# A change to a kernel

A Trainium2 kernel in raw Bass. Each change is traced through the code before it is run; then its result is given, and at the end why.

## The inputs

From the reference program:

~~~python
kernel_name = 'mk_gnn_preln_d2_gnn_r64_59b6d0'
~~~

The reference program's inputs, by name, type and shape:

~~~text
x: float32 [100000, 64]
src: int32 [50000]
dst: int32 [50000]
edge_attr_32: float32 [50000, 32]
L0_gnn_u: float32 [16, 1]
L0_gnn_W1: float32 [97, 128]
L0_gnn_b1: float32 [128]
L0_gnn_W2: float32 [128, 64]
L0_gnn_b2: float32 [64]
L1_gnn_W: float32 [64, 64]
L1_gnn_b: float32 [64]
~~~

## The kernel

This version passes the check below. Parts that the changes do not touch are left out, as marked.

~~~python
from contextlib import ExitStack
import concourse.bass as bass
from concourse import mybir
F32 = mybir.dt.float32
I32 = mybir.dt.int32
U32 = mybir.dt.uint32
U8 = mybir.dt.uint8
BF16 = mybir.dt.bfloat16
F16 = mybir.dt.float16
ALU = mybir.AluOpType
ACT = mybir.ActivationFunctionType
AX = mybir.AxisListType
P = 128
N = 100000
E = 50000
FE = 32
D = 64
HID = 128
EPS = 1e-5
COLS = 512
POS = P * COLS
BT = 4
BLK = BT * P
BLOCKS = -(-E // BLK)
PAIRS = BLOCKS // 2
STEP = 1024
UNIT = 128
PER = 8
WP = 112
CONST = (126, 127)
AHEAD = 1
REC = 66
KEY = 64
ROW = 4 * REC
GROUPS = 800
SPAN = 12
LAST = BLOCKS * PER
PAD = GROUPS * UNIT
DUMMY = STEP
ROWS = BLOCKS * STEP + DUMMY
HALF_E = E // 2
LOW = 15
SPLIT = 507 * P
LOW_TOP = SPLIT + 255
HIGH_ADD = 2 ** 16 + 256 - SPLIT
BIG = 3.4028e38
XRING = 8
HRING = 2
LEAD = 4
SP_LOADS = (6, 4)
RRING = 4
WRING = 4
ORING = 3
TAIL = 12
SRC_REC, SRC_WIN, SRC_HOT, SRC_EXP, SRC_ADD, SRC_PUT = 1, 3, 5, 6, 7, 9
DST_TAKE, DST_CONV, DST_REC, DST_WIN, DST_HOT, DST_EXP, DST_ADD, DST_PUT = 1, 2, 3, 6, 8, 9, 10, 12
assert BLOCKS % 2 == 0 and N <= BLOCKS * STEP and PAD % STEP == 0
assert HALF_E < 2 ** LOW and LOW_TOP < 255 * 256 and PAD + HIGH_ADD < 2 ** 17
assert BT * REC <= DUMMY // P * D
assert HRING * STEP <= SPAN * GROUPS // 2
def valid(n):
    return 0 <= n < BLOCKS
def build(nc, x, src, dst, edge_attr, u, W1, b1, W2, b2, W, b, src_keys, dst_keys, src_cols, dst_cols, dst_lines, out):
    T = nc.dram_tensor("node_table", [ROWS, D], F32).ap()
    rows_src = nc.dram_tensor("rows_src", [3, POS], F32).ap()
    rows_dst = nc.dram_tensor("rows_dst", [1, POS], F32).ap()
    recs = [nc.dram_tensor(f"records{s}", [(BLOCKS + 1) * BLK, REC], F32).ap() for s in range(2)]
    with ExitStack() as ctx:
        def sb(name, shape, dt=F32):
            return ctx.enter_context(nc.sbuf_tensor(name, shape, dt))
        def ps(name, shape):
            return ctx.enter_context(nc.psum_tensor(name, shape, F32))
        def sem(name):
            return ctx.enter_context(nc.semaphore(name))
        def several(name, k):
            return [sem(f"{name}_{b_}") for b_ in range(k)]
        def two(name):
            return several(name, 2)
        ident = sb("ident", [P, P])
        one = sb("one", [P, P])
        pos_i = sb("pos_i", [P, COLS], I32)
        pos_f = sb("pos_f", [P, COLS])
# ... lines 83 to 159 left out
        wrong1 = sb("wrong1", [P, 1])
        fast = sb("fast", [1, 1], I32)
        xa = [sb(f"xa{b_}", [P, BT, D]) for b_ in range(XRING)]
# ... lines 163 to 172 left out
        win = [sb(f"win{b_}", [P, 8, REC]) for b_ in range(WRING)]
# ... lines 174 to 179 left out
        mv = [sb(f"mv{b_}", [P, BT, 2]) for b_ in range(2)]
        sd = [sb(f"sd{b_}", [P, BT]) for b_ in range(2)]
        rstd = [sb(f"rstd{b_}", [P, BT]) for b_ in range(2)]
        nmr = [sb(f"nmr{b_}", [P, BT]) for b_ in range(2)]
        hn = [sb(f"hn{b_}", [P, BT, D]) for b_ in range(2)]
# ... lines 185 to 189 left out
        p_m = [ps(f"p_m{b_}", [P, BLK]) for b_ in range(2)]
# ... lines 191 to 213 left out
        s_base = sem("starts_summed")
        s_wrong = sem("wrong_counted")
        s_wsum = sem("wrong_summed")
        s_fast = sem("choice_made")
        table_ok = sem("table_ok")
        s_tail = sem("tail_filled")
        s_tt = two("to_turn")
        s_pt = two("pe_turned")
        s_pw = sem("pe_weights")
        s_flip = sem("flips_counted")
        s_keys = sem("keys_made")
        s_gi = sem("gather_indices_ready")
        s_col = sem("sorted_columns_copied")
        s_row = sem("rows_ready")
        s_rw = sem("rows_written")
        s_wts = sem("weights_ready")
        pool_blocks = sem("pool_blocks")
        pe_blocks = sem("pe_blocks")
        sp_steps = sem("sp_steps")
        s_r0 = sem("r0_ready")
        s_preset = sem("windows_preset")
        s_preset1 = sem("dst_onehots_preset")
        s_start = sem("src_starts_ready")
        gathered = several("gathered", XRING)
        rows_in = two("rows_in")
        scaled, turned, scanned, feats_ok = sem("scaled"), sem("turned"), sem("scanned"), sem("feats_ok")
        z_ok, hid_ok, m_ok = sem("z_ok"), sem("hid_ok"), sem("m_ok")
        copied, keyed = sem("records_copied"), sem("keys_copied")
        rec_out = several("rec_out", RRING)
        win_in = several("win_in", WRING)
        hot_ok, expanded, added = sem("hot_ok"), sem("expanded"), sem("added")
        d_in = [two(f"dense_in{s}") for s in range(2)]
        d_out = [several(f"dense_out{s}", ORING) for s in range(2)]
        tail_in, tail_out = sem("tail_rows_in"), sem("tail_rows_out")
        stat_ok, var_ok, sd_ok, rstd_ok = sem("stat_ok"), sem("var_ok"), sem("sd_ok"), sem("rstd_ok")
        h_ok, ht_ok, hts_ok = sem("h_ok"), sem("ht_ok"), sem("hts_ok")
        g_dense_in, g_dense_ok, g_dense_out = two("g_dense_in"), two("g_dense_ok"), two("g_dense_out")
        g_row_in, g_row_ok, g_sent = two("g_row_in"), two("g_row_ok"), two("g_sent")
        g_pad, g_dst_in, g_rows_stored = sem("g_pad"), sem("g_dst_in"), sem("g_rows_stored")
        g_edge, g_source, g_x = sem("g_edge"), sem("g_source"), sem("g_x")
        g_bits, g_high, g_row = sem("g_bits"), sem("g_high"), sem("g_row")
        g_stat, g_var, g_sd, g_rstd = sem("g_stat"), sem("g_var"), sem("g_sd"), sem("g_rstd")
        g_norm, g_h, g_ht, g_c = sem("g_norm"), sem("g_h"), sem("g_ht"), sem("g_c")
        g_agg, g_carry, g_y, g_rec, g_stored = sem("g_agg"), sem("g_carry"), sem("g_y"), sem("g_rec"), sem("g_stored")
        turn_from, moves = [], 9 * 10 // 2
        for k in range(10, 17):
            turn_from.append(moves % 2)
            moves += 1 + (k - 9)
            turn_from.append(moves % 2)
            moves += 9
# ... lines 264 to 266 left out
        def as_row(c):
            return c.rearrange("(a n) -> a n", a=1)
        def as_rows(c):
            return c.rearrange("(p j) -> p j", j=COLS)
        def win_count(k):
            return sum(16 * PER for j in range(k % WRING, k + 1, WRING))
        def delta(k):
            side, n = divmod(k, BLOCKS)
            return p_d[side][n % len(p_d[side])][:, 0:BT * D].rearrange("p (t d) -> p t d", d=D)
        tail_rows = [ka, kb, ha, hb, tm, td, nodef, gidx_f, dn_f, ds_f, ends, sign_out]
        assert len(tail_rows) == TAIL and TAIL % 2 == 0
        ringed = (PAIRS, PAIRS - TAIL // 2)
        def tail_of(m):
            return tail_rows[m - (BLOCKS - TAIL)][:, :]
        def tail_block(table, m):
            return table[STEP * m:STEP * (m + 1), :].rearrange("(p s) d -> p (s d)", p=P)
        def rows_of(table, k):
            return table[STEP * 2 * k:STEP * (2 * k + 2), :].rearrange("(b p t) d -> p b (t d)", b=2, p=P)
        def looped_rows(table, m):
            return table[bass.ds(STEP * m, STEP), :].rearrange("(q p t) d -> p q (t d)", p=P, t=2)
        def buf_rows(tile, b_=0):
            return tile[:, b_, :].rearrange("p (q r) -> p q r", q=4)
        rec_bytes = [recs[s].rearrange("e r -> (e r)").bitcast(U8) for s in range(2)]
        def window_rows(side, at):
            return rec_bytes[side][bass.ds(at, WP * ROW)].rearrange("(p b) -> p b", b=ROW)
        def rec_rows(side, n):
            return recs[side][BLK * n:BLK * (n + 1), :].rearrange("(p t) r -> p (t r)", t=BT)
        @block.sync
        def _(sp):
# ... lines 296 to 316 left out
            for t in (T, out):
                sp.dma_start(t[BLOCKS * STEP:ROWS, :].rearrange("(p c) d -> p (c d)", p=P), pad_rec[:, :]).then_inc(s_tail, 16)
            def store_row(r, tile, nth):
                sp.wait_ge(s_row, nth)
                sp.dma_start(as_rows(rows_src[r]), tile[:, :]).then_inc(s_rw, 16)
# ... lines 322 to 325 left out
            def windows(side, m):
                g = BLOCKS * side + m
                starts = start_row[side][0:1, PER * m:PER * m + SP_LOADS[side]]
                _, at = nc.values_load_multi_w_load_instructions(starts, engines=[mybir.EngineType.SP], min_val=0, max_val=E * ROW,
                                                                 skip_runtime_bounds_check_because="each start is a count of rows, lowered to its limit on the chip")
                for n in range(AHEAD + 1) if m == 0 else [min(m + AHEAD, BLOCKS - 1)]:
                    stored = BLOCKS * side + n
                    sp.wait_ge(rec_out[stored % RRING], 16 * (stored // RRING + 1))
                if side == 1 or m == BLOCKS - 1:
                    sp.wait_ge(expanded, g - WRING + 1)
                for q in range(SP_LOADS[side]):
                    sp.dma_start(win[g % WRING][0:WP, q, :].bitcast(U8), window_rows(side, at[q])).then_inc(win_in[g % WRING], 16)
            def load_dense(side, k, table):
                if k >= 2 or side == 1:
                    sp.wait_ge(added, BLOCKS * side + max(2 * k - 2, 0))
                sp.dma_start(din[k % 2][:, :, :], rows_of(table, k)).then_inc(d_in[side][k % 2], 16)
            def store_dense(side, k, table):
                sp.wait_ge(added, BLOCKS * side + 2 * k + 2)
                sp.dma_start(rows_of(table, k), dout[k % ORING][:, :, :]).then_inc(d_out[side][k % ORING], 16)
# ... lines 345 to 347 left out
            for n in range(BLOCKS + SRC_PUT + 2):
                if n == SRC_WIN:
                    sp.wait_ge(s_preset, WRING)
                    sp.wait_ge(s_tail, 64)
                    sp.wait_ge(s_start, 1)
# ... lines 353 to 365 left out
                def store_tail(m):
                    sp.wait_ge(added, BLOCKS + m + 1)
                    sp.dma_start(tail_block(out, m), tail_of(m)).then_inc(tail_out, 16)
# ... lines 369 to 381 left out
                def dense(side, table, to):
                    def step(n):
                        sp.dma_start(buf_rows(din[0]), looped_rows(table, n)).then_inc(g_dense_in[side], 16)
                        sp.wait_ge(g_dense_ok[side], n + 1)
                        sp.dma_start(looped_rows(to, n), buf_rows(dout[0])).then_inc(g_dense_out[side], 16)
                        sp.wait_ge(g_dense_out[side], 16 * (n + 1))
                        sp.sem_inc(sp_steps, 1)
                    with nc.sync.Fori(0, BLOCKS - 1) as n:
                        step(n)
                    step(BLOCKS - 1)
                def load_records(side):
                    with nc.sync.Fori(0, BLOCKS) as n:
                        sp.dma_start(rec[0][:, :, 0:D], recs[side][bass.ds(BLK * n, BLK), 0:D].rearrange("(p t) d -> p t d", t=BT)).then_inc(g_row_in[side], 16)
                        sp.wait_ge(g_sent[side], 16 * BT * (n + 1))
                        sp.sem_inc(sp_steps, 1)
# ... lines 397 to 414 left out
        def _(pool):
            g = nc.gpsimd
            step = [0]
            def link(ins):
                step[0] += 1
                ins.then_inc(s_pool, 1)
                pool.wait_ge(s_pool, step[0])
# ... lines 422 to 428 left out
            pool.wait_ge(s_numbers, 1)
            g.iota(limit_i[:, :], [[BLK, GROUPS // PER], [0, PER]], base=(AHEAD + 1) * BLK - 2 * WP, channel_multiplier=0).then_inc(s_numbers, 1)
            pool.wait_ge(s_numbers, 2)
            g.iota(node_of_i[:, :], [[1, STEP]], base=0, channel_multiplier=0).then_inc(s_numbers, 1)
            pool.wait_ge(s_numbers, 3)
            pool.wait_ge(s_keys, 1)
# ... lines 435 to 457 left out
            def gather_attr(n):
                behind = n - LEAD
                for t in range(BT):
                    if t == 0 and n >= XRING:
                        pool.wait_ge(turned, n - XRING + 1)
                    if t == 1 and valid(behind):
                        pool.wait_ge(feats_ok, behind + 1)
                    elif t == 2 and valid(behind - SRC_ADD):
                        pool.wait_ge(added, behind - SRC_ADD + 1)
                    elif t == 3 and valid(behind - SRC_HOT):
                        pool.wait_ge(hot_ok, behind - SRC_HOT + 1)
                    g.indirect_dma_start(
                        out=xa[n % XRING][:, t, 0:FE], out_offset=None, in_=edge_attr,
                        in_offset=bass.IndirectOffsetOnAxis(ap=gi[0][:, BT * n + t:BT * n + t + 1], axis=0)).then_inc(gathered[n % XRING], 16)
            def gather_x(n):
                k = BLOCKS + n
                behind = n - LEAD
                if n < XRING:
                    pool.wait_ge(turned, k - XRING + 1)
                for t in range(BT):
                    if t == 0 and valid(behind):
                        pool.wait_ge(var_ok, behind + 1)
                    elif t == 1 and valid(behind - DST_HOT):
                        pool.wait_ge(hot_ok, BLOCKS + behind - DST_HOT + 1)
                    elif t == 2 and valid(behind):
                        pool.wait_ge(h_ok, behind + 1)
                    elif t == 3 and valid(behind - DST_ADD):
                        pool.wait_ge(added, BLOCKS + behind - DST_ADD + 1)
                    g.indirect_dma_start(
                        out=xa[k % XRING][:, t, :], out_offset=None, in_=T,
                        in_offset=bass.IndirectOffsetOnAxis(ap=gi[1][:, BT * n + t:BT * n + t + 1], axis=0)).then_inc(gathered[k % XRING], 16)
            pool.wait_ge(s_gi, 1)
            for n in range(BLOCKS):
                gather_attr(n)
            for b_ in range(XRING):
                pool.wait_ge(gathered[b_], 16 * BT * len(range(b_, BLOCKS, XRING)))
            pool.wait_ge(s_base, 2)
            for r, t in enumerate(hot1):
                g.tensor_copy(t[96:P, :, :], ident[96:P, CONST[1]:CONST[1] + 1].unsqueeze(2).to_broadcast([P - 96, PER, UNIT])).then_inc(s_preset1, 1)
                pool.wait_ge(s_preset1, r + 1)
            pool.wait_ge(s_fast, 1)
# ... lines 499 to 504 left out
                def scatter(side, table):
                    with g.Fori(0, BLOCKS) as n:
                        pool.wait_ge(g_row_ok[side], n + 1)
                        pool.sem_inc(pool_blocks, 1)
                        for t in range(BT):
                            g.indirect_dma_start(
                                out=table, out_offset=bass.IndirectOffsetOnAxis(ap=stage_i[:, t:t + 1], axis=0),
                                in_=whole[:, t, :], in_offset=None, compute_op=ALU.add).then_inc(g_sent[side], 16)
                    pool.wait_ge(g_sent[side], 16 * BT * BLOCKS)
# ... lines 514 to 529 left out
        def _(act):
            s = nc.scalar
            def count_below(plane):
                for k in range(SPAN):
                    last = s.activation(sign_out[:, :], plane[:, :], ACT.Sign, bias=bound[:, k:k + 1], scale=-1.0,
                                        accum_out=signs[:, k:k + 1])
                    last.then_inc(s_signs, 1)
                    signs_n[0] += 1
                    if k < SPAN - 1:
                        act.wait_ge(s_signs, signs_n[0])
# ... lines 540 to 566 left out
            for r, t in enumerate(win):
                s.copy(t[96:P, :, 0:D], added_rows[96:P, :].unsqueeze(1).to_broadcast([P - 96, PER, D])).then_inc(s_preset, 1)
                act.wait_ge(s_preset, r + 1)
            def upper_windows(side, m):
                g = BLOCKS * side + m
                starts = start_row[side][0:1, PER * m + SP_LOADS[side]:PER * (m + 1)]
                _, at = nc.values_load_multi_w_load_instructions(starts, engines=[mybir.EngineType.Activation], min_val=0, max_val=E * ROW,
                                                                 skip_runtime_bounds_check_because="each start is a count of rows, lowered to its limit on the chip")
                for n in range(AHEAD + 1) if m == 0 else [min(m + AHEAD, BLOCKS - 1)]:
                    stored = BLOCKS * side + n
                    act.wait_ge(rec_out[stored % RRING], 16 * (stored // RRING + 1))
                if side == 1 and m < WRING or m >= BLOCKS - DST_WIN:
                    act.wait_ge(expanded, g - WRING + 1)
                for q in range(PER - SP_LOADS[side]):
                    s.dma_start(win[g % WRING][0:WP, SP_LOADS[side] + q, :].bitcast(U8), window_rows(side, at[q])).then_inc(win_in[g % WRING], 16)
            def load_rows(k):
                act.wait_ge(feats_ok, 2 * k - 2)
                for r in range(3):
                    s.dma_start(c_rows[k % 2][FE * r:FE * (r + 1), :], rows_src[r, 2 * BLK * k:2 * BLK * (k + 1)].partition_broadcast(FE)).then_inc(rows_in[k % 2], 16)
            def hidden(n):
                act.wait_ge(z_ok, n + 1)
                s.activation(hid[n % 2][:, :].rearrange("p (t n) -> p n t", n=P), p_z[n % 2][:, :].rearrange("p (n t) -> p n t", t=BT),
                             ACT.Relu, bias=bias_z[:, :]).then_inc(hid_ok, 1)
            def record(side, n):
                k = BLOCKS * side + n
                act.wait_ge(m_ok, k + 1)
                keys = s.copy(rec[k % RRING][:, :, KEY], rn[side][:, BT * n:BT * (n + 1)])
                if side == 0:
                    keys.then_inc(keyed, 1)
                else:
                    s.copy(rec[k % RRING][:, :, 0:D], delta(k)).then_inc(copied, 1)
            def store_rec(side, n):
                k = BLOCKS * side + n
                if side == 0:
                    act.wait_ge(keyed, k + 1)
                act.wait_ge(copied, k + 1)
                s.dma_start(rec_rows(side, n), rec[k % RRING][:, :, :].rearrange("p t r -> p (t r)")).then_inc(rec_out[k % RRING], 16)
            def from_columns(to, of):
                return s.copy(to[:, :].rearrange("c (n t) -> c t n", t=BT), of[:, :].rearrange("c (t n) -> c t n", n=P))
# ... lines 606 to 633 left out
            def deviation(n):
                act.wait_ge(var_ok, n + 1)
                s.activation(sd[n % 2][:, :], mv[n % 2][:, :, 1], ACT.Sqrt, bias=eps_t[:, :]).then_inc(sd_ok, 1)
            def take_turned(n):
                act.wait_ge(ht_ok, n + 1)
                s.activation(agg[n % 2][:, :], p_g[n % 2][:, 0:2 * P], ACT.Relu).then_inc(hts_ok, 1)
# ... lines 640 to 651 left out
            with act.Else():
                with s.Fori(0, BLOCKS) as n:
                    act.wait_ge(g_var, n + 1)
                    s.activation(sd[0][:, :], mv[0][:, :, 1], ACT.Sqrt, bias=eps_t[:, :]).then_inc(g_sd, 1)
                    act.wait_ge(g_norm, n + 1)
                    for t in range(BT):
# ... lines 658 to 661 left out
        def _(dve):
            step = [0]
            v = nc.vector
            def link(ins):
                step[0] += 1
                ins.then_inc(s_v, 1)
                dve.wait_ge(s_v, step[0])
# ... lines 669 to 676 left out
            def halves_first():
                link(v.tensor_scalar(half_a[:, :].rearrange("p (q n) -> p q n", n=P), flip[:, 6:7, :].to_broadcast([P, BT, P]), -0.5, 0.5, ALU.mult, ALU.add))
            def row_of_empty():
                dve.wait_ge(s_w, 192)
                link(v.scalar_tensor_tensor(bias_z[:, :], w1u[:, :], u_s[:, 0:1], b1_s[:, :], ALU.mult, ALU.add))
                v.tensor_scalar(r0[:, :], bias_z[:, :].to_broadcast([P, P]), 0.0, None, ALU.max).then_inc(s_r0, 1)
                v.tensor_scalar(relub[:, :], b_bc[:, :], 0.0, None, ALU.max)
            def weights_turned():
                dve.wait_ge(s_pw, 1)
                v.tensor_scalar(c_neg[:, :], p_g[0][:, 0:D], -1.0, None, ALU.mult)
                v.tensor_copy(wb_s[0:D, :], p_g[1][0:D, 0:D])
                for h in range(2):
                    v.tensor_copy(wd[D * h:D * (h + 1), h, :], p_g[1][D * h:D * (h + 1), 0:D])
                link(v.tensor_tensor(c_bc[:, :], p_g[0][:, 0:D], b2_bc[:, :], ALU.add))
            def positions():
                v.tensor_copy(pos_f[:, :], pos_i[:, :])
                link(v.tensor_scalar(srcs_i[:, :], pos_i[:, :], DUMMY - 1, None, ALU.bitwise_and))
                link(v.tensor_scalar(dummy_f[:, :], srcs_i[:, :], float(BLOCKS * STEP), None, ALU.add))
                link(v.tensor_scalar(next_pos[:, :], pos_f[:, :], 1.0, None, ALU.add))
            def constant_rows():
                link(v.tensor_scalar(part_f[:, :], c_bc[:, :], ident[:, CONST[0]:CONST[0] + 1], None, ALU.mult))
                link(v.scalar_tensor_tensor(added_rows[:, :], b_bc[:, :], ident[:, CONST[1]:CONST[1] + 1], part_f[:, :], ALU.mult, ALU.add))
                v.tensor_copy(rowmax[:, :], eps_t[:, :]).then_inc(s_wts, 1)
            def bounds(first_node_i):
                link(v.tensor_scalar(low_node_i[:, 0:1], first_node_i, 7, None, ALU.logical_shift_right))
                link(v.tensor_copy(low_node[:, :], low_node_i[:, 0:1]))
                link(v.tensor_scalar(bound_u[:, :], span_f[:, :], low_node[:, 0:1], None, ALU.add))
                v.tensor_scalar(bound[:, :], bound_u[:, :], float(UNIT), UNIT / 2 - 0.5, ALU.mult, ALU.add).then_inc(s_bound, 1)
            def rows_above():
                for k in range(SPAN):
                    v.tensor_scalar(above[:, k, :], group_of[:, :], bound_u[:, k:k + 1], None, ALU.is_gt)
                dve.wait_ge(s_signs, SPAN * 2)
                link(v.tensor_scalar(less[:, 1:SPAN + 1], signs[:, :], 0.5, COLS / 2, ALU.mult, ALU.add))
                v.tensor_tensor(in_group[:, :], less[:, 1:SPAN + 1], less[:, 0:SPAN], ALU.subtract).then_inc(s_above, 1)
            def dst_group_starts():
                dve.wait_ge(s_near, 1)
                dve.wait_ge(s_cast, 2)
                v.scalar_tensor_tensor(start_row[1][:, :], near_f[:, :], float(ROW), limit[:, :], ALU.mult, ALU.min)
                v.scalar_tensor_tensor(over2[:, :], near_f[:, :], float(ROW), limit[:, :], ALU.mult, ALU.is_gt)
                link(v.tensor_tensor(over[:, 0:LAST], near_f[:, 1:LAST + 1], near_f[:, 0:LAST], ALU.subtract))
                link(v.scalar_tensor_tensor(over[:, 0:LAST], over[:, 0:LAST], float(WP), over2[:, 0:LAST], ALU.is_gt, ALU.add))
                link(v.reduce_sum(wrong[0:1, 1:2], over[:, 0:LAST], AX.X))
                link(v.tensor_scalar(wrong[0:1, 5:6], near_f[:, LAST:LAST + 1], float(E), None, ALU.not_equal))
            def group_starts():
                dve.wait_ge(s_near, 2)
                v.scalar_tensor_tensor(start_row[0][:, :], start_f[:, :], float(ROW), limit[:, :], ALU.mult, ALU.min).then_inc(s_start, 1)
            def group_checks():
                last = LAST
                link(v.scalar_tensor_tensor(over2[:, :], start_f[:, :], float(ROW), limit[:, :], ALU.mult, ALU.is_gt))
                link(v.tensor_tensor(over[:, 0:last], start_f[:, 1:last + 1], start_f[:, 0:last], ALU.subtract))
                link(v.scalar_tensor_tensor(over[:, 0:last], over[:, 0:last], float(WP), over2[:, 0:last], ALU.is_gt, ALU.add))
                v.reduce_sum(wrong[0:1, 0:1], over[:, 0:last], AX.X)
                link(v.tensor_scalar(wrong[0:1, 4:5], start_f[:, last:last + 1], float(E), None, ALU.not_equal))
            def beside_turn(t):
# ... lines 731 to 750 left out
                elif t == 11:
                    positions()
            def permute(tile, up, down):
                v.tensor_scalar(tm[:, :].bitcast(I32), tile[:, :], 2 ** down - 1, up, ALU.bitwise_and, ALU.logical_shift_left)
                link(v.tensor_scalar(td[:, :].bitcast(I32), tile[:, :], down, 2 ** up - 1, ALU.logical_shift_right, ALU.bitwise_and))
                link(v.scalar_tensor_tensor(tile[:, :], tile[:, :], -1024, tm[:, :].bitcast(I32), ALU.bitwise_and, ALU.bitwise_or))
                link(v.tensor_tensor(tile[:, :], tile[:, :], td[:, :].bitcast(I32), ALU.bitwise_or))
            def encode():
                v.tensor_scalar(td[:, :], node_i[:, :], 2.0, float(HIGH_ADD - LOW_TOP), ALU.mult, ALU.add)
                link(v.tensor_scalar(ka[:, :], node_i[:, :], -1.0, float(LOW_TOP), ALU.mult, ALU.add))
                link(v.scalar_tensor_tensor(tm[:, :], node_i[:, :], float(SPLIT), td[:, :], ALU.is_ge, ALU.mult))
                link(v.tensor_tensor(kb[:, :].bitcast(I32), ka[:, :], tm[:, :], ALU.add))
                link(v.scalar_tensor_tensor(ka[:, :].bitcast(I32), kb[:, :].bitcast(I32), LOW, low_i[:, :], ALU.logical_shift_left, ALU.bitwise_or))
                link(v.tensor_scalar(kb[:, :], ka[:, :], psign[:, :], None, ALU.mult))
            def pairs(tile, d):
                w = tile[:, :].rearrange("p (n t d) -> p n t d", t=2, d=d)
                return w[:, :, 0, :], w[:, :, 1, :]
            def mirror(tile, m):
                w = tile[:, :].rearrange("p (n m) -> p n m", m=m)
                return w[:, :, 0:m // 2], w[:, :, m // 2:m][:, :, ::-1]
            def sort(to_turn, turned_by, beside=lambda t: None):
# ... lines 772 to 775 left out
                def finish(ins, last):
                    if last:
                        ins.then_inc(to_turn, 1)
                    else:
                        link(ins)
                def exchange(view, arg, of=None, last=False):
                    lo, hi = view(keys[0] if of is None else of, arg)
                    to_lo, to_hi = view(keys[1], arg)
                    if of is not None:
                        link(v.tensor_copy(to_hi, hi))
                        hi = to_hi
                    v.tensor_tensor(to_lo, lo, hi, ALU.max)
                    finish(v.tensor_tensor(to_hi, lo, hi, ALU.min), last)
                    keys.reverse()
                def exchange_halves(d, of=None, half_of=None, last=False, turned_next=False):
# ... lines 791 to 801 left out
                    step[0] += 1
                    v.tensor_tensor(apart, hlo, hhi, ALU.subtract).then_inc(s_v, 1)
                    v.tensor_tensor(to_lo, lo, hi, ALU.max)
                    v.tensor_tensor(to_hi, lo, hi, ALU.min)
# ... lines 806 to 840 left out
            def to_columns(tile, turned_):
                return v.tensor_copy(tile[:, :].rearrange("c (n t) -> c t n", t=BT),
                                     turned_[:, :].rearrange("c (t n) -> c t n", n=P))
            def decode(side):
                link(v.tensor_scalar(srcs_i[:, :], sorted_in[:, :].bitcast(I32), 2 ** LOW - 1, None, ALU.bitwise_and))
                link(v.scalar_tensor_tensor(gidx_f[:, :], half_a[:, :], float(HALF_E), srcs_i[:, :], ALU.mult, ALU.add))
                v.tensor_scalar(gidx_f[:, :], gidx_f[:, :], float(E - 1), None, ALU.min).then_inc(s_tt[side], 1)
                link(v.tensor_scalar(node_i[:, :].bitcast(U32), sorted_in[:, :].bitcast(U32), LOW, None, ALU.logical_shift_right))
                v.tensor_scalar(nodef[:, :], node_i[:, :], -1.0, float(LOW_TOP), ALU.mult, ALU.add)
# ... lines 850 to 857 left out
            def prepare(side, ka, kb):
# ... lines 859 to 875 left out
                if side == 0:
# ... lines 877 to 879 left out
                    link(v.scalar_tensor_tensor(kb[:, :], ka[:, :], -1.0, next_pos[:, :], ALU.mult, ALU.add))
                    v.reciprocal(ha[:, :], kb[:, :]).then_inc(s_tt[side], 1)
                    dve.wait_ge(s_tt[side], 19)
                    v.tensor_scalar(hb[:, :], ha[:, :], -1.0, 1.0, ALU.mult, ALU.add).then_inc(s_row, 1)
                link(v.tensor_tensor(ka[:, :], nodef[:, :], dummy_f[:, :], ALU.subtract))
                v.tensor_tensor(ka[:, :], ka[:, :], ends[:, :], ALU.mult)
                link(v.scalar_tensor_tensor(kb[:, :], nodef[:, :], 1.0, ends[:, :], ALU.add, ALU.mult))
# ... lines 887 to 896 left out
            decode(0)
            link(v.tensor_copy(low_node_i[:, 1:2], nodef[:, 0:1]))
            bounds(low_node_i[:, 1:2])
            prepare(0, sorted_in, spare)
            link(v.memset(carry[:, :], 0.0))
            def scale_attr(n):
                dve.wait_ge(gathered[n % XRING], 16 * BT * (n // XRING + 1))
                v.tensor_tensor(xa[n % XRING][:, :, FE:2 * FE], xa[n % XRING][:, :, 0:FE],
                                share[:, BT * n:BT * (n + 1)].unsqueeze(2).to_broadcast([P, BT, FE]), ALU.mult).then_inc(scaled, 1)
            def scans(n):
                dve.wait_ge(turned, n + 1)
                if n % 2 == 0:
                    dve.wait_ge(rows_in[n // 2 % 2], 48 * (n // 4 + 1))
                if n >= 1:
                    dve.wait_ge(feats_ok, n)
                f, c, at = feats[n % 2], c_rows[n // 2 % 2], BLK * (n % 2)
                first = carry[:, 0:1] if n == 0 else feats[(n - 1) % 2][:, BLK - 1:BLK]
                v.tensor_tensor_scan(f[0:64, :], c[0:64, at:at + BLK], p_g[n % 2][0:64, :], first[0:64],
                                     ALU.mult, ALU.add)
                v.tensor_tensor_scan(f[64:96, :], c[64:96, at:at + BLK], p_g[n % 2][0:32, :], first[64:96],
                                     ALU.min, ALU.max).then_inc(feats_ok, 1)
            def onehots(side, m):
                k = BLOCKS * side + m
                if side == 1 and m < HRING:
                    dve.wait_ge(s_preset1, HRING)
                elif side == 1:
                    dve.wait_ge(expanded, k - HRING + 1)
                dve.wait_ge(win_in[k % WRING], win_count(k))
                v.scalar_tensor_tensor(hots[side][m % HRING][0:WP, :, :],
                                       win[k % WRING][0:WP, :, KEY:KEY + 1].to_broadcast([WP, PER, UNIT]), -float(STEP * m),
                                       node_of[0:WP, :].rearrange("p (s n) -> p s n", n=UNIT), ALU.add, ALU.is_equal).then_inc(hot_ok, 1)
            def add_dense(side, m):
                k, pair_, b_ = BLOCKS * side + m, m // 2, m % 2
                dve.wait_ge(expanded, k + 1)
                if pair_ >= ringed[side]:
                    if m == 2 * ringed[side]:
                        dve.wait_ge(tail_in, 16 * TAIL)
                    v.scalar_tensor_tensor(tail_of(m), p_e[side][m % len(p_e[side])][:, :], 0.0, tail_of(m),
                                           ALU.max, ALU.add).then_inc(added, 1)
                    return
                if b_ == 0:
                    dve.wait_ge(d_in[side][pair_ % 2], 16 * (pair_ // 2 + 1))
                    if pair_ >= ORING:
                        dve.wait_ge(d_out[side][pair_ % ORING], 16 * (pair_ // ORING))
                to = p_e[side][m % len(p_e[side])]
                if side == 0:
                    ins = v.tensor_tensor(dout[pair_ % ORING][:, b_, :], to[:, :], din[pair_ % 2][:, b_, :], ALU.add)
                else:
                    ins = v.scalar_tensor_tensor(dout[pair_ % ORING][:, b_, :], to[:, :], 0.0, din[pair_ % 2][:, b_, :], ALU.max, ALU.add)
                ins.then_inc(added, 1)
            def less_constant(n):
                dve.wait_ge(m_ok, n + 1)
                v.tensor_tensor(rec[n % RRING][:, :, 0:D], delta(n), c_neg[:, :].unsqueeze(1).to_broadcast([P, BT, D]), ALU.add).then_inc(copied, 1)
            dve.wait_ge(s_cast, 2)
            dve.wait_ge(s_near, 1)
            dve.wait_ge(s_col, 1)
            scale_attr(0)
            scale_attr(1)
            for n in range(BLOCKS + SRC_ADD):
                if valid(n):
                    scans(n)
                if valid(n - SRC_ADD):
                    add_dense(0, n - SRC_ADD)
                if valid(n + 2):
                    scale_attr(n + 2)
                if valid(n - SRC_HOT):
                    onehots(0, n - SRC_HOT)
                if valid(n - SRC_REC):
                    less_constant(n - SRC_REC)
                if n == 1:
                    rows_above()
                if n == 9:
                    dve.wait_ge(s_dcols, 16)
                    permute(gi[1], 3, 7)
                    v.tensor_copy(rowmax[:, :], eps_t[:, :]).then_inc(s_drows, 1)
                if n == 3:
                    group_starts()
                if n == 10:
                    dst_group_starts()
                if n == 13:
                    group_checks()
                if n == 15:
                    v.reduce_sum(wrong1[:, :], wrong[:, :], AX.X).then_inc(s_wrong, 1)
                if n == 17:
                    dve.wait_ge(s_wsum, 1)
                    v.tensor_scalar(fast[:, :], p_m[1][0:1, 0:1], 0.0, None, ALU.is_equal).then_inc(s_fast, 1)
            dve.wait_ge(table_ok, 1)
            dve.wait_ge(s_fast, 1)
            links = step[0]
            with dve.If(dve.value_load(fast[0:1, 0:1], min_val=0, max_val=1)):
                def moments(n):
                    k = BLOCKS + n
                    dve.wait_ge(gathered[k % XRING], 16 * BT * (k // XRING + 1))
                    for t in range(BT):
                        last = v.bn_stats(stat[n % 2][:, t, :], xa[k % XRING][:, t, :])
                    last.then_inc(stat_ok, 1)
                    dve.wait_ge(stat_ok, n + 1)
                    for t in range(BT):
                        last = v.bn_aggr(mv[n % 2][:, t, :], stat[n % 2][:, t, :])
                    last.then_inc(var_ok, 1)
                def normalize(n):
                    dve.wait_ge(sd_ok, n + 1)
                    v.reciprocal(rstd[n % 2][:, :], sd[n % 2][:, :]).then_inc(rstd_ok, 1)
                    dve.wait_ge(rstd_ok, n + 1)
                    for t in range(BT):
                        last = v.tensor_scalar(hn[n % 2][:, t, :], xa[(BLOCKS + n) % XRING][:, t, :], mv[n % 2][:, t, 0:1], rstd[n % 2][:, t:t + 1],
                                               ALU.subtract, ALU.mult)
                    last.then_inc(h_ok, 1)
                for n in range(BLOCKS + DST_ADD):
                    if valid(n):
                        moments(n)
                    if valid(n - DST_HOT):
                        onehots(1, n - DST_HOT)
                    if valid(n):
                        normalize(n)
                    if valid(n - DST_ADD):
                        add_dense(1, n - DST_ADD)
            with dve.Else():
                step[0] = links
                dve.wait_ge(s_col, 2)
                def dense(side, row):
                    def step(n):
                        dve.wait_ge(g_dense_in[side], 16 * (n + 1))
                        v.tensor_tensor(dout[0][:, 0, :].rearrange("p (q d) -> p q d", d=D),
                                        din[0][:, 0, :].rearrange("p (q d) -> p q d", d=D),
                                        row[:, :].unsqueeze(1).to_broadcast([P, 2 * BT, D]), ALU.add).then_inc(g_dense_ok[side], 1)
                        dve.wait_ge(g_dense_out[side], 16 * (n + 1))
                        v.tensor_copy(rowmax[:, :], eps_t[:, :])
                    with v.Fori(0, BLOCKS - 1) as n:
                        step(n)
                    step(BLOCKS - 1)
                def stage_rows(side):
                    with v.Fori(0, BLOCKS) as n:
                        dve.wait_ge(g_row_in[side], 16 * (n + 1))
                        v.tensor_copy(whole[:, :, :], rec[0][:, :, 0:D])
                        v.tensor_copy(stage_i[:, :], sx[:, bass.ds(BT * n, BT)]).then_inc(g_row_ok[side], 1)
                        dve.wait_ge(g_sent[side], 16 * BT * (n + 1))
                        v.tensor_copy(rowmax[:, :], eps_t[:, :])
# ... lines 1035 to 1048 left out
                with v.Fori(0, BLOCKS) as n:
# ... lines 1050 to 1053 left out
                    dve.wait_ge(g_bits, n + 1)
                    v.scalar_tensor_tensor(srow_a[:, :], source_i[:, :], -STEP, srow_a[:, :], ALU.bitwise_and, ALU.bitwise_or).then_inc(g_high, 1)
                    dve.wait_ge(g_high, n + 1)
                    v.tensor_tensor(source_i[:, :], srow_a[:, :], srow_b[:, :], ALU.bitwise_or).then_inc(g_row, 1)
# ... lines 1058 to 1066 left out
                    dve.wait_ge(g_sd, n + 1)
                    v.reciprocal(rstd[0][:, :], sd[0][:, :]).then_inc(g_rstd, 1)
                    dve.wait_ge(g_rstd, n + 1)
                    v.scalar_tensor_tensor(nmr[0][:, :], mv[0][:, :, 0], -1.0, rstd[0][:, :], ALU.mult, ALU.mult).then_inc(g_norm, 1)
                    dve.wait_ge(g_ht, n + 1)
                    v.tensor_copy(rowmax[:, :], eps_t[:, :])
# ... lines 1073 to 1078 left out
                    v.scalar_tensor_tensor(whole[:, :, :], p_m[0][:, 0:BT * D].rearrange("p (t d) -> p t d", d=D), 0.0,
                                           relub[:, :].unsqueeze(1).to_broadcast([P, BT, D]),
                                           ALU.max, ALU.subtract).then_inc(g_rec, 1)
                    dve.wait_ge(g_stored, 16 * (n + 1))
                    v.tensor_copy(rowmax[:, :], eps_t[:, :])
# ... lines 1084 to 1087 left out
        def _(pe):
# ... lines 1089 to 1091 left out
            def turn(to, of):
                for q in range(BT):
                    last = tr(to[:, q * P:(q + 1) * P], of[:, q * P:(q + 1) * P], ident[:, :])
                return last
            def turn_columns(to, of):
                for t in range(BT):
                    last = tr(to[:, t * P:(t + 1) * P], of[:, t::BT], ident[:, :])
                return last
            def sum_starts(side, nth):
                pe.wait_ge(s_above, nth)
                for h, row in enumerate(p_s[side]):
                    for k in range(SPAN):
                        last = mm(row[0:1, 0:400], in_group[:, k:k + 1], above[:, k, 400 * h:400 * (h + 1)],
                                  start=k == 0, stop=k == SPAN - 1)
                last.then_inc(s_base, 1)
            def sort_turns(to_turn, turned_by, between):
                for t, which in enumerate(turn_from):
                    pe.wait_ge(to_turn, t + 1)
                    last = turn(p_t, key_tiles[which])
                    if t == 13:
                        last = turn(p_u, hb)
                    last.then_inc(turned_by, 1)
                    between(t)
            def between_turns(t):
                if t == 7:
                    sum_starts(1, 1)
                elif t == 5:
                    pe.wait_ge(s_r0, 1)
                    mm(p_g[0][:, 0:D], r0[:, :], w2_s[:, :], start=True, stop=True)
                    tr(p_g[1][:, 0:D], w_s[:, :], ident[0:D, 0:D]).then_inc(s_pw, 1)
            def index_turns(side):
                pe.wait_ge(s_tt[side], 15)
                turn_columns(p_t, gidx_f).then_inc(s_pt[side], 1)
                pe.wait_ge(s_tt[side], 16)
                mm(p_u[:, 258:259], shifted[:, 0:P], side_out[:, 0:1], start=True, stop=True)
                mm(p_u[:, 259:260], shifted[:, 2:P + 2], side_out[:, 1:2], start=True, stop=True).then_inc(s_pt[side], 1)
            sort_turns(s_tt[0], s_pt[0], between_turns)
            index_turns(0)
            pe.wait_ge(s_tt[0], 17)
            tr(p_u[0:1, 0:P], rowmax[:, :], ident[:, :]).then_inc(s_pt[0], 1)
            pe.wait_ge(s_tt[0], 18)
            mm(p_u[:, 256:257], pmax[0:1, 0:P], one[0:1, 0:1], start=True, stop=True).then_inc(s_pt[0], 1)
            pe.wait_ge(s_tt[0], 19)
            turn_columns(p_u, ha).then_inc(s_pt[0], 1)
# ... lines 1136 to 1140 left out
            def turn_attr(n):
                if n == 1:
                    pe.wait_ge(s_col, 2)
                pe.wait_ge(scaled, n + 1)
                for t in range(BT):
                    last = tr(p_g[n % 2][0:2 * FE, t::BT], xa[n % XRING][:, t, :], ident[:, :])
                last.then_inc(turned, 1)
            def layer1(n):
                pe.wait_ge(feats_ok, n + 1)
                mm(p_z[n % 2][:, :], w1_s[:, :], feats[n % 2][:, :], start=True, stop=True).then_inc(z_ok, 1)
            def layer2(n):
                pe.wait_ge(hid_ok, n + 1)
                if n >= 1:
                    pe.wait_ge(copied, n)
                for t in range(BT):
                    last = mm(p_m[0][:, D * t:D * (t + 1)], hid[n % 2][:, P * t:P * (t + 1)], w2_s[:, :], start=True, stop=True)
                last.then_inc(m_ok, 1)
            def expand(side, m):
                k = BLOCKS * side + m
                ring = p_e[side]
                to = ring[m % len(ring)]
                if side == 1 or m >= 2:
                    pe.wait_ge(added, max(k - len(ring) + 1, BLOCKS * side))
                stream(to, BLK)
                pe.wait_ge(hot_ok, k + 1)
                for s in range(PER):
                    last = mm(to[:, D * s:D * (s + 1)], hots[side][m % HRING][:, s, :], win[k % WRING][:, s, 0:D], start=True, stop=True)
                last.then_inc(expanded, 1)
            def stream(bank, width):
                mm(bank[:, 0:width], one[:, :], one[:, :].unsqueeze(1).to_broadcast([P, width // P, P]), start=True, stop=True)
            turn_attr(0)
            for n in range(BLOCKS + SRC_EXP):
                if valid(n + 1):
                    turn_attr(n + 1)
                if n == 2:
                    sum_starts(0, 2)
                if n == 17:
                    pe.wait_ge(s_wrong, 1)
                    mm(p_m[1][0:1, 0:1], wrong1[:, 0:1], one[:, 0:1], start=True, stop=True).then_inc(s_wsum, 1)
                if valid(n - SRC_EXP):
                    expand(0, n - SRC_EXP)
                if valid(n - 1):
                    layer2(n - 1)
                if valid(n):
                    layer1(n)
            pe.wait_ge(s_fast, 1)
            with pe.If(pe.value_load(fast[0:1, 0:1], min_val=0, max_val=1)):
                def turn_h(n):
                    pe.wait_ge(h_ok, n + 1)
                    for h in range(2):
                        last = tr(p_g[n % 2][:, P * h:P * (h + 1)], hn[n % 2][:, 2 * h:2 * h + 2, :].rearrange("p t d -> p (t d)"), ident[:, :])
                    last.then_inc(ht_ok, 1)
                def conv(n):
                    k = BLOCKS + n
                    pe.wait_ge(hts_ok, n + 1)
                    pe.wait_ge(copied, max(k - 1, BLOCKS))
                    for h in range(2):
                        last = mm(p_d[1][n % 2][:, P * h:P * (h + 1)], agg[n % 2][:, P * h:P * (h + 1)], wd[:, :, :].rearrange("p t d -> p (t d)"),
                                  start=True, stop=True)
                    last.then_inc(m_ok, 1)
                for n in range(BLOCKS + DST_EXP):
                    if valid(n - DST_EXP):
                        expand(1, n - DST_EXP)
                    if valid(n - DST_EXP) and valid(n - DST_EXP + 1):
                        pe.wait_ge(added, max(BLOCKS + n - DST_EXP + 1 - len(p_e[1]) + 1, BLOCKS))
# ... lines 1206 to 1226 left out
_INS = ['x', 'src', 'dst', 'edge_attr_32', 'L0_gnn_u', 'L0_gnn_W1', 'L0_gnn_b1', 'L0_gnn_W2', 'L0_gnn_b2',
        'L1_gnn_W', 'L1_gnn_b']
def kernel(**inputs):
# ... lines 1230 to 1237 left out
    def halves(a):
        t = _np.full((2, POS // 2), PAD, _np.int32)
        t[:, :HALF_E] = a.reshape(2, HALF_E)
        return t.reshape(P, COLS)
    def lines(a, fill):
        t = _np.full(POS, fill, _np.int32)
        t[:E] = a
        return t.reshape(P, COLS)
    def columns(a, fill):
        return _np.ascontiguousarray(lines(a, fill).reshape(P, P, BT).transpose(1, 0, 2)).reshape(P, COLS)
# ... lines 1248 to 1252 left out
    for name, a in laid.items():
        arrays[f"in_{name}_dram"] = a
        args.append(nc.dram_tensor(f"in_{name}_dram", a.shape, _mybir.dt.from_np(a.dtype), kind="ExternalInput").ap())
    args.append(nc.dram_tensor("out_dram", (ROWS, D), _mybir.dt.float32, kind="ExternalOutput").ap())
# ... lines 1257 to 1261 left out
~~~

## The check

Each version is built for the chip and then run in the instruction-level simulator with its race detector on. The run must end, and the outputs must be finite and agree with the reference within bounds. A version can fail by a data race, a semaphore race, a deadlock, NaN or inf, wrong values, a read of memory that it has not written, or a refusal by the build. The simulator fills memory that was never written with NaN and refuses most reads of bytes that still belong to an earlier tile.

## Change 1, to the kernel above

~~~diff
--- before.py
+++ after.py
@@ -54,6 +54,7 @@
 TAIL = 12
 SRC_REC, SRC_WIN, SRC_HOT, SRC_EXP, SRC_ADD, SRC_PUT = 1, 3, 5, 6, 7, 9
 DST_TAKE, DST_CONV, DST_REC, DST_WIN, DST_HOT, DST_EXP, DST_ADD, DST_PUT = 1, 2, 3, 6, 8, 9, 10, 12
+KEY_AT, RSTD_AT = 416, 448
 assert BLOCKS % 2 == 0 and N <= BLOCKS * STEP and PAD % STEP == 0
 assert HALF_E < 2 ** LOW and LOW_TOP < 255 * 256 and PAD + HIGH_ADD < 2 ** 17
 assert BT * REC <= DUMMY // P * D
@@ -239,6 +240,7 @@
         scaled, turned, scanned, feats_ok = sem("scaled"), sem("turned"), sem("scanned"), sem("feats_ok")
         z_ok, hid_ok, m_ok = sem("z_ok"), sem("hid_ok"), sem("m_ok")
         copied, keyed = sem("records_copied"), sem("keys_copied")
+        keys_up = sem("window_keys_in_psum")
         rec_out = several("rec_out", RRING)
         win_in = several("win_in", WRING)
         hot_ok, expanded, added = sem("hot_ok"), sem("expanded"), sem("added")
@@ -915,15 +917,21 @@
                                      ALU.mult, ALU.add)
                 v.tensor_tensor_scan(f[64:96, :], c[64:96, at:at + BLK], p_g[n % 2][0:32, :], first[64:96],
                                      ALU.min, ALU.max).then_inc(feats_ok, 1)
+            def key_at(k):
+                return p_m[1][0:WP, KEY_AT + PER * (k % 2):KEY_AT + PER * (k % 2 + 1)]
+            def keys_to_psum(side, m):
+                k = BLOCKS * side + m
+                dve.wait_ge(win_in[k % WRING], win_count(k))
+                v.tensor_copy(key_at(k), win[k % WRING][0:WP, :, KEY]).then_inc(keys_up, 1)
             def onehots(side, m):
                 k = BLOCKS * side + m
                 if side == 1 and m < HRING:
                     dve.wait_ge(s_preset1, HRING)
                 elif side == 1:
                     dve.wait_ge(expanded, k - HRING + 1)
-                dve.wait_ge(win_in[k % WRING], win_count(k))
+                dve.wait_ge(keys_up, k + 1)
                 v.scalar_tensor_tensor(hots[side][m % HRING][0:WP, :, :],
-                                       win[k % WRING][0:WP, :, KEY:KEY + 1].to_broadcast([WP, PER, UNIT]), -float(STEP * m),
+                                       key_at(k).unsqueeze(2).to_broadcast([WP, PER, UNIT]), -float(STEP * m),
                                        node_of[0:WP, :].rearrange("p (s n) -> p s n", n=UNIT), ALU.add, ALU.is_equal).then_inc(hot_ok, 1)
             def add_dense(side, m):
                 k, pair_, b_ = BLOCKS * side + m, m // 2, m % 2
@@ -957,6 +965,8 @@
                     scans(n)
                 if valid(n - SRC_ADD):
                     add_dense(0, n - SRC_ADD)
+                if valid(n - SRC_HOT):
+                    keys_to_psum(0, n - SRC_HOT)
                 if valid(n + 2):
                     scale_attr(n + 2)
                 if valid(n - SRC_HOT):
@@ -977,7 +987,6 @@
                     group_checks()
                 if n == 15:
                     v.reduce_sum(wrong1[:, :], wrong[:, :], AX.X).then_inc(s_wrong, 1)
-                if n == 17:
                     dve.wait_ge(s_wsum, 1)
                     v.tensor_scalar(fast[:, :], p_m[1][0:1, 0:1], 0.0, None, ALU.is_equal).then_inc(s_fast, 1)
             dve.wait_ge(table_ok, 1)
@@ -996,13 +1005,16 @@
                     last.then_inc(var_ok, 1)
                 def normalize(n):
                     dve.wait_ge(sd_ok, n + 1)
-                    v.reciprocal(rstd[n % 2][:, :], sd[n % 2][:, :]).then_inc(rstd_ok, 1)
+                    up = p_m[1][:, RSTD_AT + BT * (n % 2):RSTD_AT + BT * (n % 2 + 1)]
+                    v.reciprocal(up, sd[n % 2][:, :]).then_inc(rstd_ok, 1)
                     dve.wait_ge(rstd_ok, n + 1)
                     for t in range(BT):
-                        last = v.tensor_scalar(hn[n % 2][:, t, :], xa[(BLOCKS + n) % XRING][:, t, :], mv[n % 2][:, t, 0:1], rstd[n % 2][:, t:t + 1],
-                                               ALU.subtract, ALU.mult)
+                        last = v.scalar_tensor_tensor(hn[n % 2][:, t, :], xa[(BLOCKS + n) % XRING][:, t, :], mv[n % 2][:, t, 0:1],
+                                                      up[:, t:t + 1].to_broadcast([P, D]), ALU.subtract, ALU.mult)
                     last.then_inc(h_ok, 1)
                 for n in range(BLOCKS + DST_ADD):
+                    if valid(n - DST_HOT):
+                        keys_to_psum(1, n - DST_HOT)
                     if valid(n):
                         moments(n)
                     if valid(n - DST_HOT):
@@ -1174,7 +1186,7 @@
                     turn_attr(n + 1)
                 if n == 2:
                     sum_starts(0, 2)
-                if n == 17:
+                if n == 15:
                     pe.wait_ge(s_wrong, 1)
                     mm(p_m[1][0:1, 0:1], wrong1[:, 0:1], one[:, 0:1], start=True, stop=True).then_inc(s_wsum, 1)
                 if valid(n - SRC_EXP):
~~~

### Trace

1. The diff in order.
   - Constants: `KEY_AT, RSTD_AT = 416, 448`, column offsets into `p_m[1]`.
   - A new semaphore `keys_up`.
   - `key_at(k)`: `p_m[1][0:112, 416 + 8*(k%2) : 424 + 8*(k%2)]`. `keys_to_psum` copies the `KEY` column of `win[k % 4]` there and increments `keys_up`. `onehots` waits on `keys_up` and reads that slice in place of `win`.
   - Side 0 Vector loop: `keys_to_psum(0, n - 5)` goes between `add_dense` and `scale_attr(n + 2)`.
   - Vector: the line `if n == 17:` is removed, so the `s_wsum` wait and the write of `fast` fall under `n == 15`.
   - `normalize`: the reciprocal goes to `p_m[1]` columns 448 to 455, and the four `tensor_scalar` become `scalar_tensor_tensor` with a broadcast `up`.
   - Side 1 Vector loop: `keys_to_psum(1, n - 8)` comes first in each trip.
   - Tensor engine: the choice matmul moves from `n == 17` to `n == 15`.

2. Columns and bytes. `p_m[1]` is `[P, BLK]` with BLK = 512 fp32, which is 2048 bytes, one bank. Keys take columns 416 to 431 and reciprocals take 448 to 455. Both lie inside the bank and apart from column 0, which the choice matmul writes. That matmul has `start=True`, which clears written-bits over the bank's quadrant but no data, so the keys there survive it.

3. Operands. Does any new Vector instruction take two PSUM tensors? `onehots` takes the keys from PSUM and `node_of` from SBUF. `normalize` takes `xa` from SBUF, a `[P,1]` scalar `mv` from SBUF and `up` from PSUM. The Trainium skill's PSUM page allows one PSUM tensor input and 4-byte writes by VectorE, and every one here is F32. The arithmetic stays (x - mean) * rstd. Shapes agree: `[112, 8]` into `[112, 8]`, and `[P, 64]` throughout for `hn`.

4. Read after write on Vector. `keys_to_psum` increments `keys_up` once per k, and `onehots` waits for k + 1: k = 0 waits for 1, k = 50 for 51, and side 1 continues from `BLOCKS`. The reciprocal is followed by `dve.wait_ge(rstd_ok, n + 1)`. Both reads are fenced by completion counts.

5. Is `win[k % 4]` reloaded while the copy still reads it? The copy completes before `keys_up` reaches k + 1, then `hot_ok`, then `expanded`. The loads that print a guard wait for `expanded` at g - 3, so the new read is upstream of that count.

6. Does the earlier `win_in` wait stall on `scale_attr(n + 2)`? At n = 5 the copy needs window 0, hence records 0 and 1, whose `copied` counts come from `less_constant` in trips 1 and 2. At n = 10 it needs window 5, hence records up to 6, copied in trip 7. None of these needs attribute block n + 2. `group_starts` has run at n = 3. This placement closes.

7. The moved choice. Vector at trip 15 runs, in order, `scans(15)`, `add_dense(0, 8)`, `keys_to_psum(0, 10)`, `scale_attr(17)`, `onehots(0, 10)`, `less_constant(14)`, then `v.reduce_sum(wrong1...).then_inc(s_wrong, 1)`, then `dve.wait_ge(s_wsum, 1)`. The last wait has its partner in the Tensor engine trip 15, `pe.wait_ge(s_wrong, 1)` followed by the matmul.
   Question: can Vector reach the `reduce_sum` before the Tensor engine has passed its `s_wrong` wait?

8. What Vector needs first. `scans(15)` needs `turned` 16, given by `turn_attr(15)` in Tensor trip 14. `add_dense(0, 8)` needs `expanded` 9, given by `expand(0, 8)` in Tensor trip 14. Both are there.
   `less_constant(n - SRC_REC)` with SRC_REC = 1 is `less_constant(14)`, whose first line is `dve.wait_ge(m_ok, n + 1)`, so `m_ok` must reach 15.

9. Who raises `m_ok` to 15? On side 0 only `layer2` prints an increment, one per call: `last.then_inc(m_ok, 1)`. The Tensor loop calls `layer2(n - 1)`, so trips 1 to 14 issue `layer2(0)` to `layer2(13)` and leave `m_ok` = 14. The fifteenth is `layer2(14)` in trip 15.
   Trip 15 in order is `turn_attr(16)`, then `if n == 15: pe.wait_ge(s_wrong, 1)` and the matmul, then `expand(0, 9)`, `layer2(14)`, `layer1(15)`. The wait stands ahead of `layer2(14)`. The later increments by `conv` lie behind the `s_fast` wait, also on this engine.

10. The cycle. Tensor waits for `s_wrong` = 1. `s_wrong` comes from Vector's `reduce_sum` in trip 15, behind the wait for `m_ok` = 15. `m_ok` = 15 comes from `layer2(14)`, behind Tensor's wait. Each engine runs its own stream in order, so neither moves.
    With `n == 17` the Tensor wait came after trips 15 and 16 had issued `layer2(14)` and `layer2(15)`, so Vector could finish trip 15. Moving it two trips earlier removed that slack. Trip 15 runs in the data-independent loop, ahead of `If`, and BLOCKS = ceil(50000/512) = 98, so 14 and 15 are valid indices.

11. Could the two engines even arrive there? Tensor trip 15 begins with `turn_attr(16)`, needing `scaled` 17 from `scale_attr(16)` in Vector trip 14, which is issued. Vector trip 14 needs `m_ok` 14 from `layer2(13)` in Tensor trip 14, also issued. So both arrive and both stop.

12. Remaining places. On side 1, `p_d[1]` and `p_e[1]` are bound in left-out lines, so whether `conv` or `expand` shares the bank of `p_m[1]` with the Vector keys cannot be settled. It would be met only after the choice. On side 0, `p_s` is left out too; `sum_starts(0, 2)` runs in trip 2, before the first key at trip 5.

13. Weighing. The keys and reciprocals are legal and fenced as far as printed, with a possible bank conflict on side 1 left open and later. The circular wait at trip 15 does not depend on timing or data and comes first, so the forecast is a hang.

Verdict before the run: it deadlocks (chance of passing: 3 in 100).

### Result

The version deadlocked.

~~~text
DeadlockException: Deadlock detected!
simulate(): machine quiescent with 44 timeline(s) still parked — deadlock:
  core 0 I-12345: parked on SemWait { wait: SyncWait { sync_type: semaphore, id: 159, ant_name: Some("m_ok"), wait_mode: sem_ge_imm, wait_value: Some(15), wait_reg: None }, receive_overhead_ns: 7 }
  core 0 I-17325: parked on SemWait { wait: SyncWait { sync_type: semaphore, id: 119, ant_name: Some("wrong_counted"), wait_mode: sem_ge_imm, wait_value: Some(1), wait_reg: None }, receive_overhead_ns: 29 }
[cut]
~~~

## Trying a fix

Steps 8 to 10 found this fault: I-12345 is `less_constant(14)` parked on `m_ok` 15, and I-17325 is the choice matmul's wait for `wrong_counted` 1. The message is cut after these. The repair must issue `layer2(14)` before that wait while keeping the choice in trip 15.

~~~diff
--- before.py
+++ after.py
@@ -1187,7 +1187,4 @@
                 if n == 2:
                     sum_starts(0, 2)
-                if n == 15:
-                    pe.wait_ge(s_wrong, 1)
-                    mm(p_m[1][0:1, 0:1], wrong1[:, 0:1], one[:, 0:1], start=True, stop=True).then_inc(s_wsum, 1)
                 if valid(n - SRC_EXP):
                     expand(0, n - SRC_EXP)
@@ -1196,4 +1193,7 @@
                 if valid(n):
                     layer1(n)
+                if n == 15:
+                    pe.wait_ge(s_wrong, 1)
+                    mm(p_m[1][0:1, 0:1], wrong1[:, 0:1], one[:, 0:1], start=True, stop=True).then_inc(s_wsum, 1)
             pe.wait_ge(s_fast, 1)
             with pe.If(pe.value_load(fast[0:1, 0:1], min_val=0, max_val=1)):
~~~

Before the moved wait, `expand(0, 9)` needs `hot_ok` 10 from Vector trip 14, `layer2(14)` needs `copied` 14 from the same trip, and `layer1(15)` needs `feats_ok` 16 from `scans(15)`. None needs `s_wsum`, so `m_ok` reaches 15 and the cycle opens. The matmul still follows the key reads of trip 15. The main risk is side 1, where left-out bindings may put Tensor writes into the bank of `p_m[1]`; a pass remains more likely. Chance of passing: 68 in 100.

The patched version passed the check.

The run confirms that the cycle is gone in the simulator; the patched version was not run on a chip. The patch cures the fault and keeps the whole change; the choice matmul only moves behind `layer1(15)`. "The repair must issue `layer2(14)` before that wait" is too strict: raising `s_wrong` ahead of `less_constant(14)` on Vector would also open the cycle. "I-12345 is `less_constant(14)`" is not settled: the message names no engine, and ScalarE's `record(0, 14)` waits for the same count.

## Why change 1 failed

The rule comes from the code: one engine's stream runs in order, so two waits on different engines close a cycle when each stands ahead of the increment the other needs. Before the change, `if n == 17:` put the Tensor wait after `layer2(14)` and `layer2(15)`.

A chip would hang too (not run): the Trainium skill's hang page lists an unsatisfiable set of semaphore waits as a cause, and its TensorE page says only weight loads are pulled ahead, while matmuls stay in program order.

The trace in hindsight. The forecast was right. Steps 9 and 10 decided it, and they hold. Recounted, step 7's indices and step 11's arrival hold as well.

Steps 12 and 13 rested on left-out bindings of `p_s`, `p_d` and `p_e`. The patched version keeps the same keys and reciprocals in `p_m[1]` and passed, so the simulator's race detector did not object to them; whether a chip could see a bank collision stays open. Step 5 covers only the loads whose `expanded` guard is printed.

To carry over. When a wait is moved earlier in its engine's stream, list what the other engine waits for before its matching increment. Check that none of those counts needs, directly or through a third engine, something that the waiting engine issues only behind the moved wait. In an unrolled loop, count within the trip as well as across trips.
